# A change to a kernel

A Trainium2 kernel in raw Bass. Each change is traced through the code before it is run; then its result is given, and at the end why.

## The inputs

From the reference program:

~~~python
kernel_name = 'mk_conv_preact_d2_conv_nchw256_r2_8e9379'
~~~

The reference program's inputs, by name, type and shape:

~~~text
x: float32 [16, 128, 32, 32]
L0_conv_router_w: float32 [8, 256]
L0_conv_fused_w: float32 [1024, 16, 3, 3]
L0_conv_shared_w: float32 [128, 16, 1, 1]
L0_conv_gn_shared_g: float32 [128]
L0_conv_gn_shared_b: float32 [128]
L0_conv_expert_g: float32 [8, 128]
L0_conv_expert_b: float32 [8, 128]
L1_conv_qkv_w: float32 [384, 128]
L1_conv_qkv_b: float32 [384]
L1_conv_proj_w: float32 [128, 128]
L1_conv_proj_b: float32 [128]
L1_conv_cpb_w1: float32 [128, 2]
L1_conv_cpb_b1: float32 [128]
L1_conv_cpb_w2: float32 [8, 128]
L1_conv_dw_w: float32 [128, 1, 7, 7]
~~~

## The kernel

This version passes the check below. Parts that the changes do not touch are left out, as marked.

~~~python
from contextlib import ExitStack
import concourse.bass as bass
from concourse import mybir
F32 = mybir.dt.float32
F16 = mybir.dt.float16
BF16 = mybir.dt.bfloat16
I32 = mybir.dt.int32
U32 = mybir.dt.uint32
ALU = mybir.AluOpType
ACT = mybir.ActivationFunctionType
AX = mybir.AxisListType
B, C, H, W = 16, 128, 32, 32
PIX = H * W
HALF = PIX // 2
E = 8
TOP = 2
QD = 32
Q = C // QD
HEADS, HD = 8, 16
WS = 8
TOK = WS * WS
ROWS = H // WS
WROW = PIX // ROWS
PAIRS = (PIX // TOK) // 2
PAD = 3
HP = H + 2 * PAD
DWK = 7
TAP_RING = 3
HANK = 64
SLOT = B * HP
EPS = 1e-5
BN = float(1.0 / (1.0 + 1e-5) ** 0.5)
REL = 2 * WS - 1
GC = C // E
SH = 2 * 3 * GC
WPAD = W + 2
RUN = H * WPAD + W
WQ, WK, WV, WP, WSH = (C * n for n in range(5))
RWM = 5 * C
RWS = RWM + E
CW2 = RWS + E
EXG = CW2 + HEADS
EXB = EXG + E
VEC = EXB + E
SHG, SHB, BQ, BK, BV, BP = range(VEC, VEC + 6)
WCOLS = VEC + 6
AV4, AV16, OM = 0, C, 2 * C
PM = 2 * C + QD
CCOLS = PM + 2
ID, ID2, SEL, EYE, ONE, TBL = 0, C, 2 * C, 2 * C + 4 * C, 2 * C + 4 * C + B, 2 * C + 4 * C + B + C
TABLE = WS * REL * WS
TCOLS = TBL + TABLE
G_CONV, G_QKV, G_IMAGE = 6, 8, 16
SM_SETUP, SM_IMAGE = 4, PAIRS + 2
P_QK = 2
P_Y = 3
P_SILU = 5
P_X = 5
SEMS = """
w_loaded x_loaded0 x_loaded1 x_loaded2 x_loaded3
setup_dve setup_act setup_pe setup_pool
xin_loaded xn_saved rows_loaded xn_done chosen chosen_w g_ready
y_copied bn_done aggr_done squares_done sums_done sm_ready setup_read group_read group_square group_var
rstd_done coef_scale coef_shift coefs_done silu_done sum_shared sum_first xr_done
xw_done xr_saved x1_loaded q_hi k_hi q_lo k_lo q_saved k_split k_saved stacked0 stacked1
v_done v_turned v_hi vt_done vt_saved vp_done s_ready s_max mx_done c_hi c_lo ct_done st_ready exp_done pv_done
recip_done o_done acc_done acc_saved
tap_zero tap_loaded0 tap_loaded1 tap_loaded2 tap_hi tap_lo tap_ready dw_ready dw_copied pe_turned acc_loaded out_done stored settled_sp settled_pool settled_dve
""".split()
def program(nc, x, wa, wx, dw, l1, cst, tmp, out):
    with ExitStack() as ctx:
        def sb(name, shape, dt=F32):
            return ctx.enter_context(nc.sbuf_tensor(name, shape, dt))
        def bank(name):
            return ctx.enter_context(nc.psum_tensor(name, [C, 512], F32))
        vt = sb("vt", [C, QD * SLOT])
        vt16 = vt[:, :].bitcast(F16).rearrange("p (i b c y) -> p i b c y", i=2, b=B, c=QD)
        pe_t = vt[:, :].rearrange("p (i b c y) -> p i b c y", i=2, b=B, c=QD)[:, :, :, :, 0:H // 2]
        vst = sb("vst", [C, 2, QD, HP], F16)
        xall = vt[:, 0:B * PIX].rearrange("p (b n) -> p b n", b=B)
        xsh = sb("xsh", [SH, TOP, H + 1, WPAD])
        y = sb("y", [C, 3, PIX])
        tc = y[:, :, :].rearrange("p k n -> p (k n)")
        xin = sb("xin", [C, PIX])
        xn = sb("xn", [C, H + 2, WPAD])
        xr = sb("xr", [C, PIX])
        x1 = sb("x1", [C, PIX])
        xw = sb("xw", [C, PIX])
        vn = sb("vn", [C, PIX])
        vtmp = sb("vtmp", [C, PIX])
        o = sb("o", [C, PIX])
# ... lines 92 to 97 left out
        TAPS = 2 * DWK * 2 * QD
# ... lines 99 to 101 left out
        vp = sb("vp", [C, 2 * PAIRS, Q, QD])
        wsel = sb("wsel", [SH, TOP, 2 * C])
        w = sb("w", [C, WCOLS])
        cc = sb("cc", [C, CCOLS])
# ... lines 106 to 126 left out
        ct = sb("ct", [C, C], BF16)
        btot = sb("btot", [C, 1])
        sst = sb("sst", [C, 2 * B, 6])
        smv = sb("smv", [C, B, 2])
# ... lines 131 to 138 left out
        hb = o[:, 0:TABLE]
        free = [y[:, n, :] for n in range(3)] + [xin[:, :], xr[:, :], x1[:, :], xw[:, :], o[:, :]]
        free += [t[:, :, :].rearrange("p t n -> p (t n)").bitcast(F32) for t in (qhl, khl)]
        free.append(pt[:, :, :, :, :].rearrange("p s w i n -> p (s w i n)"))
# ... lines 143 to 148 left out
        sbk = [bank("s0"), bank("s1")]
        tbk = [bank("t0"), bank("t1")]
        pvb = bank("pv")
        sm = bank("sm")
        smb = sm[:, :].bitcast(BF16)
        xs = nc.dram_tensor("xs", [C, (H + 2) * WPAD], F32).ap()
        sq_d = nc.dram_tensor("sq_d", [2, C, PIX], F16).ap()
        sk_d = nc.dram_tensor("sk_d", [2, C, 2 * PIX], F16).ap()
        acc_d = nc.dram_tensor("acc_d", [B, C, PIX], F32).ap()
        sem = {n: ctx.enter_context(nc.semaphore(n)) for n in SEMS}
        tap_loaded = [sem[f"tap_loaded{n}"] for n in range(TAP_RING)]
        stacked = [sem["stacked0"], sem["stacked1"]]
        x_loaded = [sem[f"x_loaded{n}"] for n in range(4)]
        def use_base(b):
            last = isinstance(b, int) and b == B - 1
            return 2 * G_CONV + G_QKV + G_IMAGE * b - (G_CONV if last else 0)
        def conv_use(j):
            if isinstance(j, int) and j < 2:
                return (G_CONV + G_QKV) * j
            return use_base(j - 2)
        def qkv_use(j):
            if isinstance(j, int) and j == 0:
                return G_CONV
            last = isinstance(j, int) and j == B - 1
            return use_base(j - 1) + (0 if last else G_CONV)
        def proj_use(b):
            if isinstance(b, int) and b >= B - 2:
                return use_base(b) + (G_QKV if b == B - 2 else 0)
            return use_base(b) + G_CONV + G_QKV
        LAST_USE = proj_use(B - 1) + 2
        def small_slots(b):
            names = [f"max{p}" for p in range(PAIRS)]
            if not (isinstance(b, int) and b >= B - 2):
                names.insert(P_Y + 1, "gn_y")
                names.append("gn_x")
            return {n: k for k, n in enumerate(names)}
        def sm_use(b, name):
            before = SM_IMAGE * b - (2 if isinstance(b, int) and b == B - 1 else 0)
            return SM_SETUP + 5 + small_slots(b)[name] + before
        def images(eng, step):
            step(0, True, True, True)
            with eng.Fori(1, B - 3) as b:
                step(b, True, True, True)
            step(B - 3, True, True, False)
            step(B - 2, True, False, False)
            step(B - 1, False, False, False)
        block = ctx.enter_context(nc.Block())
        @block.sync
        def _(sp):
            xb = x.rearrange("b c h w -> c b (h w)")
            sp.dma_start(w[:, :], wa).then_inc(sem["w_loaded"], 16)
            sp.dma_start(cc[:, :], cst).then_inc(sem["w_loaded"], 16)
            sp.dma_start(tc[:, 0:TCOLS], tmp).then_inc(sem["w_loaded"], 16)
            sp.dma_start(l1s[:, :], l1).then_inc(sem["w_loaded"], 16)
            for n in range(4):
                sp.dma_start(xall[:, 4 * n:4 * n + 4, :], xb[:, 4 * n:4 * n + 4, :]).then_inc(x_loaded[n], 16)
            def save_qk(j):
                sp.wait_ge(sem["q_lo"], 2 * j + 2)
                sp.sem_inc(sem["settled_sp"], 1)
                if not (isinstance(j, int) and j == 0):
                    sp.wait_ge(sem["stacked1"], 96 * j)
                    sp.sem_inc(sem["settled_sp"], 1)
                sp.dma_start(sq_d.rearrange("t c n -> c t n"), qhl[:, :, :]).then_inc(sem["q_saved"], 16)
                sp.wait_ge(sem["k_split"], j + 1)
                sp.sem_inc(sem["settled_sp"], 1)
                sp.dma_start(sk_d.rearrange("t c n -> c t n"),
                             kpar[:, :, :, :, :].rearrange("p t w a m -> p t (w a m)")).then_inc(sem["k_saved"], 16)
            def stack_qk(j, half):
                if half == 0:
# ... lines 218 to 220 left out
                    sp.sem_inc(sem["settled_sp"], 1)
                if not (isinstance(j, int) and j == 0):
                    sp.wait_ge(sem["st_ready"], PAIRS * (j - 1) + PAIRS // 2 * (half + 1))
                    sp.sem_inc(sem["settled_sp"], 1)
                n, m = HALF * half, 2 * HALF * half
                for part, t in enumerate((0, 1, 0)):
                    sp.dma_start(qs[QD * part:QD * part + QD, :, n:n + HALF],
                                 sq_d[t, :, n:n + HALF].rearrange("(i c) n -> c i n", i=Q)).then_inc(stacked[half], 16)
                for part, t in enumerate((0, 0, 1)):
                    sp.dma_start(ks[QD * part:QD * part + QD, :, m:m + 2 * HALF],
                                 sk_d[t, :, m:m + 2 * HALF].rearrange("(i c) n -> c i n", i=Q)).then_inc(stacked[half], 16)
            def image_acc(b):
                return acc_d[b] if isinstance(b, int) else acc_d[bass.ds(b, 1)].rearrange("b c n -> c (b n)")
            def save_xr(j):
                sp.wait_ge(sem["xr_done"], j + 1)
                sp.sem_inc(sem["settled_sp"], 1)
                sp.dma_start(image_acc(j), xr[:, :]).then_inc(sem["xr_saved"], 16)
            def load_x1(b):
                sp.wait_ge(sem["acc_saved"], 16 * b)
                sp.sem_inc(sem["settled_sp"], 1)
                sp.wait_ge(sem["xr_saved"], 16 * b + 16)
                sp.sem_inc(sem["settled_sp"], 1)
                sp.dma_start(x1[:, :], image_acc(b)).then_inc(sem["x1_loaded"], 16)
            def place_v(b):
                sp.wait_ge(sem["vt_done"], b + 1)
                sp.sem_inc(sem["settled_sp"], 1)
                images16 = vt[:, :].bitcast(F16).rearrange("p (i n) -> p i n", i=2)
                for part in range(2):
                    for i in range(2):
                        dst = images16[C // 2 * part:C // 2 * (part + 1), i, bass.ds(b * QD * HP, QD * HP)]
                        src = vst[C // 2 * i:C // 2 * (i + 1), part, :, :].rearrange("p c y -> p (c y)")
                        sp.dma_start(dst, src).then_inc(sem["vt_saved"], 16)
            def load_taps(c):
                if c == 0:
                    sp.wait_ge(sem["tap_zero"], 1)
                if c >= TAP_RING:
                    sp.wait_ge(sem["tap_lo"], c - TAP_RING + 1)
                for m in range(2):
                    src = bass.AP(dw.tensor, (QD * m + c) * 2 * DWK * HANK, [[1, QD], [HANK, 2 * DWK], [1, QD]])
                    dst = taps[QD * m:QD * m + QD, c % TAP_RING, :].rearrange("p (r x) -> p r x", x=2 * QD)
                    sp.dma_start(dst[:, :, QD * m:QD * m + QD], src).then_inc(tap_loaded[c % TAP_RING], 16)
            def save_acc(b):
                sp.wait_ge(sem["acc_done"], 2 * b + 2)
                sp.sem_inc(sem["settled_sp"], 1)
                sp.dma_start(image_acc(b), x1[:, :]).then_inc(sem["acc_saved"], 16)
            def step(b, has1, has2, has3):
                place_v(b)
                load_x1(b)
                if has1:
                    save_qk(b + 1)
                    stack_qk(b + 1, 0)
                if has2:
                    save_xr(b + 2)
                if has1:
                    stack_qk(b + 1, 1)
                else:
                    for c in range(TAP_RING):
                        load_taps(c)
# ... lines 279 to 292 left out
        def _(pool):
# ... lines 294 to 303 left out
            def choose(j):
                if isinstance(j, int) and j == 0:
                    pool.wait_ge(sem["setup_dve"], 31)
                    pool.wait_ge(sem["setup_pool"], 2)
                else:
                    pool.wait_ge(sem["g_ready"], conv_use(j - 1) + G_CONV)
                    pool.wait_ge(sem["coefs_done"], j)
                pool.sem_inc(sem["settled_pool"], 1)
                nc.gpsimd.tensor_copy(gb[:, 0, 0:1], w[:, SHG:SHG + 1])
                nc.gpsimd.tensor_copy(gb[:, 1, 0:1], w[:, SHB:SHB + 1])
                for k in range(TOP):
                    e = pool.value_load(rnum[0:1, bass.ds(4 * j + 2 + k, 1)], min_val=0, max_val=E - 1)
                    pool.dma_start(wsel[:, k, :], wx[bass.ds(e, 1)].rearrange("e p n -> p (e n)")
# ... lines 317 to 320 left out
            def load_x(j):
                if not (isinstance(j, int) and j == 0):
                    pool.wait_ge(sem["sum_shared"], j)
                    pool.sem_inc(sem["settled_pool"], 1)
                src = x[j] if isinstance(j, int) else x[bass.ds(j, 1)]
                src = src.rearrange("c h w -> c (h w)") if isinstance(j, int) else src.rearrange("b c h w -> c (b h w)")
                pool.dma_start(xin[:, :], src).then_inc(sem["xin_loaded"], 16)
            def load_rows(j):
                pool.wait_ge(sem["xn_saved"], 16 * j + 16)
                pool.sem_inc(sem["settled_pool"], 1)
                for k in range(TOP):
                    e = pool.value_load(rnum[0:1, bass.ds(4 * j + 2 + k, 1)], min_val=0, max_val=E - 1)
                    size = (H + 2) * WPAD
                    for s in range(2):
                        src = bass.AP(xs.tensor, e * (GC * size) + s * WPAD, [[1, 3], [size, GC], [1, RUN]])
                        dst = xsh[SH // 2 * s:SH // 2 * (s + 1), k, :, :].rearrange("p h w -> p (h w)")[:, 0:RUN]
                        pool.dma_start(dst, src).then_inc(sem["rows_loaded"], 16)
            def rsqrt(j, n, count):
                pool.wait_ge(sem["group_var"], 2 * j + n + 1)
                nc.gpsimd.tensor_tensor(rstd[:, 0:count], var[:, 0:count], power[:, 0, 0:count],
                                        ALU.pow).then_inc(sem["rstd_done"], 1)
            def step(b, has1, has2, has3):
                pool.wait_ge(sem["v_turned"], b + 1)
                pool.sem_inc(sem["settled_pool"], 1)
# ... lines 345 to 377 left out
        def _(act):
            act.wait_ge(sem["setup_pe"], 1)
            act.activation(hb[:, 0:TABLE // 2], tbk[0][:, 0:TABLE // 2], ACT.Silu, scale=BN)
            act.activation(hb[:, TABLE // 2:], sbk[0][:, 0:TABLE // 2], ACT.Silu, scale=BN).then_inc(sem["setup_act"], 1)
            act.wait_ge(sem["setup_pe"], 2)
            act.activation(xw[:, 0:512], tbk[1][:, :], ACT.Sigmoid, scale=BN).then_inc(sem["setup_act"], 1)
            for n in range(2):
                act.wait_ge(sem["setup_dve"], (14, 19)[n])
                act.activation(rs[:, 8:16], rs[:, 0:8], ACT.Exp, bias=rs[:, 16:17],
                               accum_out=rs[:, 17:18]).then_inc(sem["setup_act"], 1)
            def normalise(j):
# ... lines 389 to 393 left out
                else:
                    act.wait_ge(sem["xn_saved"], 16 * j)
                    act.wait_ge(sem["g_ready"], conv_use(j - 1) + G_CONV)
                    sc, sh = gn0[:, 0, bass.ds(j, 1)], gn0[:, 1, bass.ds(j, 1)]
                act.activation(xn[:, 1:H + 1, 1:W + 1], xin[:, :].rearrange("p (y x) -> p y x", x=W), ACT.Identity, bias=sh, scale=sc).then_inc(sem["xn_done"], 1)
                act.wait_ge(sem["xn_done"], j + 1)
                if not (isinstance(j, int) and j == 0):
                    act.wait_ge(sem["rows_loaded"], 32 * TOP * j)
                act.dma_start(xs, xn[:, :, :].rearrange("p h w -> p (h w)")).then_inc(sem["xn_saved"], 16)
            def copy_y(j, k):
                u = conv_use(j)
                if k == 0:
                    if isinstance(j, int) and j == 0:
                        act.wait_ge(sem["setup_dve"], 33)
                    else:
                        act.wait_ge(sem["xr_done"], j)
                for h in range(2):
                    act.wait_ge(sem["g_ready"], u + 2 * k + h + 1)
                    act.activation(y[:, k, h * HALF:(h + 1) * HALF], g[h][:, :],
                                   ACT.Identity).then_inc(sem["y_copied"], 1)
            def silu(j, k):
                act.wait_ge(sem["coefs_done"], j + 1)
                act.activation(y[:, k, :], y[:, k, :], ACT.Silu, bias=coef[:, 1, k:k + 1],
                               scale=coef[:, 0, k:k + 1]).then_inc(sem["silu_done"], 1)
            def window(j):
                act.wait_ge(sem["coef_shift"], 2 * j + 2)
                if not (isinstance(j, int) and j == 0):
                    act.wait_ge(sem["g_ready"], qkv_use(j - 1) + G_QKV)
                else:
                    act.wait_ge(sem["setup_dve"], 33)
                src = xr[:, :].rearrange("p (wy r wx c) -> p wy r wx c", wy=ROWS, r=WS, wx=ROWS)
                dst = xw[:, :].rearrange("p (wy wx r c) -> p wy r wx c", wy=ROWS, r=WS, wx=ROWS)
                for wy in range(ROWS):
                    last = act.activation(dst[:, wy], src[:, wy], ACT.Identity, bias=coef2[:, 1:2],
                                          scale=coef2[:, 0:1])
                last.then_inc(sem["xw_done"], 1)
            def high_qk(b, n):
                dst, col, used, each, hi = ((qhl, BQ, "q_saved", 16, "q_hi"), (khl, BK, "k_split", 1, "k_hi"))[n]
                act.wait_ge(sem[used], each * b)
                for h in range(2):
                    act.wait_ge(sem["g_ready"], qkv_use(b) + 2 * n + h + 1)
                    act.activation(dst[:, 0, h * HALF:(h + 1) * HALF], g[h][:, :], ACT.Identity,
                                   bias=w[:, col:col + 1]).then_inc(sem[hi], 1)
            def v_out(b):
                u = qkv_use(b)
                act.wait_ge(sem["v_turned"], b)
                for h in range(2):
                    act.wait_ge(sem["g_ready"], u + 4 + h + 1)
                    act.activation(vn[:, h * HALF:(h + 1) * HALF], g[h][:, :], ACT.Identity,
                                   bias=w[:, BV:BV + 1]).then_inc(sem["v_done"], 1)
                act.wait_ge(sem["pv_done"], PAIRS * b)
                for h in range(2):
                    act.wait_ge(sem["g_ready"], u + 6 + h + 1)
                    for par in range(2):
                        rows = slice(TOK * par, TOK * par + TOK)
                        act.activation(vp[rows, PAIRS * h:PAIRS * (h + 1), :, HD * par:HD * par + HD],
                                       g[h][rows, :].rearrange("p (w i c) -> p w i c", w=PAIRS, i=Q),
                                       ACT.Identity).then_inc(sem["vp_done"], 1)
            def exponential(b, p):
                s = PAIRS * b + p
                act.wait_ge(sem["st_ready"], s + 1)
                act.wait_ge(sem["pv_done"], PAIRS * b + max(p - 1, 0))
                act.activation(pt[:, p % 2].rearrange("p w i n -> p (w i n)"), tbk[p % 2][:, :],
                               ACT.Exp).then_inc(sem["exp_done"], 1)
            def step(b, has1, has2, has3):
                if has2:
                    copy_y(b + 2, 0)
# ... lines 461 to 493 left out
            def pe_out(c):
                act.wait_ge(sem["dw_ready"], c + 1)
                act.activation(pe_t[:, :, :, c, :], (sbk + tbk)[c % 4][:, :].rearrange("p (b h y) -> p h b y", h=2, b=B),
                               ACT.Identity).then_inc(sem["dw_copied"], 1)
            for c in range(QD):
                if c == 1:
                    act.wait_ge(sem["acc_saved"], 16 * B)
                if c % 2:
                    act.dma_start(acc[c // 2], acc_d[c // 2]).then_inc(sem["acc_loaded"], 16)
# ... lines 503 to 511 left out
        def _(dve):
            v = nc.vector
            step_no = [0]
            def link(ins):
                step_no[0] += 1
                ins.then_inc(sem["setup_dve"], 1)
                dve.wait_ge(sem["setup_dve"], step_no[0])
# ... lines 519 to 581 left out
            dve.wait_ge(sem["sm_ready"], 4)
            v.tensor_tensor(btot[:, :], sm[:, 0:1], w[:, BP:BP + 1], ALU.add).then_inc(sem["setup_read"], 1)
            dve.wait_ge(sem["setup_read"], 4)
            link(v.tensor_scalar(w[:, BQ:BQ + 1], w[:, BQ:BQ + 1], HD ** -0.5, None, ALU.mult))
            def group_sums(j, n, count):
                v.tensor_tensor(sq[:, 0:count], mv[:, 0:count, 0], mv[:, 0:count, 0],
                                ALU.mult).then_inc(sem["squares_done"], 1)
                dve.wait_ge(sem["squares_done"], 2 * j + n + 1)
                v.tensor_tensor(mv[:, 0:count, 1], mv[:, 0:count, 1], sq[:, 0:count],
                                ALU.add).then_inc(sem["sums_done"], 1)
            def group_variance(j, n, count, use):
                dve.wait_ge(sem["sm_ready"], use)
                v.tensor_copy(gs[:, 0:count, :].rearrange("p k t -> p (k t)"),
                              sm[:, 0:2 * count]).then_inc(sem["group_read"], 1)
                dve.wait_ge(sem["group_read"], 2 * j + n + 1)
                v.tensor_tensor(sq[:, 0:count], gs[:, 0:count, 0], gs[:, 0:count, 0],
                                ALU.mult).then_inc(sem["group_square"], 1)
                dve.wait_ge(sem["group_square"], 2 * j + n + 2)
                v.scalar_tensor_tensor(out=var[:, 0:count], in0=gs[:, 0:count, 1], scalar=EPS,
                                       in1=sq[:, 0:count], op0=ALU.add,
                                       op1=ALU.subtract).then_inc(sem["group_var"], 1)
            def y_stats(j, k):
                for h in range(2):
                    dve.wait_ge(sem["y_copied"], 6 * j + 2 * k + h + 1)
                    last = v.bn_stats(st[:, 2 * k + h, :], y[:, k, h * HALF:(h + 1) * HALF])
                if k == 2:
                    last.then_inc(sem["bn_done"], 1)
# ... lines 609 to 615 left out
            def y_coefs(j):
                dve.wait_ge(sem["rstd_done"], 2 * j + 1)
                dve.wait_ge(sem["chosen"], j + 1)
                if not (isinstance(j, int) and j == 0):
                    dve.wait_ge(sem["silu_done"], 3 * j)
                v.tensor_tensor(coef[:, 0, :], rstd[:, :], gb[:, 0, :], ALU.mult).then_inc(sem["coef_scale"], 1)
                dve.wait_ge(sem["coef_scale"], 2 * j + 1)
                v.tensor_tensor(shift[:, :], gs[:, :, 0], coef[:, 0, :], ALU.mult).then_inc(sem["coef_shift"], 1)
                dve.wait_ge(sem["coef_shift"], 2 * j + 1)
                v.tensor_tensor(coef[:, 1, :], gb[:, 1, :], shift[:, :], ALU.subtract).then_inc(sem["coefs_done"], 1)
            def residual(j, part):
                wk = [(route[:, j, k:k + 1] if isinstance(j, int)
                       else route[:, :, :].rearrange("p b t -> p (b t)")[:, bass.ds(4 * j + k, 1)]) for k in range(TOP)]
                if part == 0:
                    dve.wait_ge(sem["silu_done"], 3 * j + 1)
                    if not (isinstance(j, int) and j == 0):
                        dve.wait_ge(sem["xr_saved"], 16 * j)
                        dve.wait_ge(sem["xw_done"], j)
                    v.tensor_tensor(xr[:, :], y[:, 0, :], xin[:, :], ALU.add).then_inc(sem["sum_shared"], 1)
                    return
                if part == 1:
                    dve.wait_ge(sem["silu_done"], 3 * j + 2)
                    dve.wait_ge(sem["sum_shared"], j + 1)
                    v.scalar_tensor_tensor(out=xr[:, :], in0=y[:, 1, :], scalar=wk[0], in1=xr[:, :],
                                           op0=ALU.mult, op1=ALU.add).then_inc(sem["sum_first"], 1)
                    return
                dve.wait_ge(sem["silu_done"], 3 * j + 3)
                dve.wait_ge(sem["sum_first"], j + 1)
# ... lines 644 to 646 left out
                for h in range(2):
                    last = v.bn_stats(st[:, h, :], xr[:, h * HALF:(h + 1) * HALF])
                last.then_inc(sem["bn_done"], 1)
                dve.wait_ge(sem["bn_done"], 2 * j + 2)
# ... lines 651 to 654 left out
            def x_coefs(j):
                dve.wait_ge(sem["rstd_done"], 2 * j + 2)
                v.tensor_copy(coef2[:, 0:1], rstd[:, 0:1]).then_inc(sem["coef_scale"], 1)
                v.scalar_tensor_tensor(out=coef2[:, 1:2], in0=gs[:, 0, 0:1], scalar=-1.0, in1=rstd[:, 0:1],
                                       op0=ALU.mult, op1=ALU.mult).then_inc(sem["coef_shift"], 1)
            def maxima(b, p):
                s = PAIRS * b + p
                dve.wait_ge(sem["s_ready"], s + 1)
                v.tensor_reduce(mx[:, :], sbk[p % 2][:, :].rearrange("p (h m) -> p h m", h=HEADS), AX.X,
                                ALU.max).then_inc(sem["s_max"], 1)
                dve.wait_ge(sem["s_max"], s + 1)
                v.tensor_copy(cm[:, 0:HEADS], mx[:, :]).then_inc(sem["c_hi"], 1)
                dve.wait_ge(sem["c_hi"], s + 1)
                v.tensor_tensor(cm[:, HEADS:2 * HEADS], mx[:, :], cm[:, 0:HEADS], ALU.subtract).then_inc(sem["c_lo"], 1)
            def outputs(b, r):
                n = ROWS * b + r
                dve.wait_ge(sem["pv_done"], PAIRS * b + 2 * r + 2)
                v.reciprocal(rec[:, :], pvb[:, WROW:2 * WROW]).then_inc(sem["recip_done"], 1)
                dve.wait_ge(sem["recip_done"], n + 1)
                if r == 0 and not (isinstance(b, int) and b == 0):
                    dve.wait_ge(sem["acc_done"], 2 * b)
                v.tensor_tensor(o[:, r * WROW:(r + 1) * WROW].rearrange("p (r x c) -> p x r c", r=WS, x=ROWS),
                                pvb[:, 0:WROW].rearrange("p (x r c) -> p x r c", r=WS, x=ROWS),
                                rec[:, :].rearrange("p (x r c) -> p x r c", r=WS, x=ROWS),
                                ALU.mult).then_inc(sem["o_done"], 1)
            def low_qk(b, n):
                dst, col, hi, lo = ((qhl, BQ, "q_hi", "q_lo"), (khl, BK, "k_hi", "k_lo"))[n]
                for h in range(2):
                    part = slice(h * HALF, (h + 1) * HALF)
                    dve.wait_ge(sem[hi], 2 * b + h + 1)
                    v.scalar_tensor_tensor(out=dst[:, 1, part], in0=g[h][:, :], scalar=w[:, col:col + 1],
                                           in1=dst[:, 0, part], op0=ALU.add, op1=ALU.subtract
                                           ).then_inc(sem[lo], 1)
            def part_k(b):
                dve.wait_ge(sem["k_lo"], 2 * b + 2)
                dve.wait_ge(sem["k_saved"], 16 * b)
                for t in range(2):
                    for par in range(2):
                        last = v.tensor_scalar(kpar[:, t, :, par, :], khl[:, t, :].rearrange("p (w m) -> p w m", m=TOK),
                                               cc[:, PM + par:PM + par + 1], None, ALU.mult)
                last.then_inc(sem["k_split"], 1)
            def turn_v(b):
                dve.wait_ge(sem["v_done"], 2 * b + 2)
                dve.wait_ge(sem["vt_done"], b)
                v.transpose(vtmp[:, :].rearrange("p (c y) -> p y c", c=QD),
                            vn[:, :].rearrange("p (y x) -> p y x", x=W)[:, :, ::-1]).then_inc(sem["v_turned"], 1)
            def step(b, has1, has2, has3):
                for p in range(PAIRS):
# ... lines 703 to 705 left out
                    v.tensor_copy(ct[0:2 * HEADS, :], smb[0:2 * HEADS, 0:C]).then_inc(sem["ct_done"], 1)
                    if p < PAIRS - 1:
                        maxima(b, p + 1)
                    if p % 2 == 0 and p:
                        outputs(b, p // 2 - 1)
                    if has2 and p == TOP + 1:
                        y_stats(b + 2, TOP)
                    if has1 and p in (P_QK, P_QK + 1):
                        low_qk(b + 1, p - P_QK)
                    if has2 and p == P_Y:
                        group_variance(b + 2, 0, 3, sm_use(b, "gn_y"))
                    if has2 and p == P_Y:
                        y_coefs(b + 2)
                    if has2 and p < TOP:
                        y_stats(b + 2, p)
                    if has1 and p == P_QK + 2:
                        part_k(b + 1)
                    if has2 and p in range(P_X, P_X + 3):
                        residual(b + 2, p - P_X)
                if has1:
                    maxima(b + 1, 0)
                outputs(b, ROWS - 1)
                if has2:
                    group_variance(b + 2, 1, 1, sm_use(b, "gn_x"))
                u = proj_use(b)
                for h in range(2):
                    dve.wait_ge(sem["g_ready"], u + h + 1)
                    dve.wait_ge(sem["x1_loaded"], 16 * b + 16)
                    part = slice(h * HALF, (h + 1) * HALF)
                    v.scalar_tensor_tensor(out=x1[:, part], in0=g[h][:, :], scalar=btot[:, 0:1], in1=x1[:, part],
                                           op0=ALU.add, op1=ALU.add).then_inc(sem["acc_done"], 1)
                if has1:
                    turn_v(b + 1)
                if has2:
                    x_coefs(b + 2)
            for k in range(3):
                y_stats(0, k)
            group_variance(0, 0, 3, SM_SETUP + 1)
            y_coefs(0)
            residual(0, 0)
            residual(0, 1)
            residual(0, 2)
            group_variance(0, 1, 1, SM_SETUP + 2)
            x_coefs(0)
            low_qk(0, 0)
            low_qk(0, 1)
            part_k(0)
            turn_v(0)
            for k in range(3):
                y_stats(1, k)
            group_variance(1, 0, 3, SM_SETUP + 3)
            y_coefs(1)
            residual(1, 0)
            residual(1, 1)
# ... lines 760 to 772 left out
            def turn_back(b):
                dve.wait_ge(sem["dw_copied"], QD)
                if b >= 2:
                    dve.wait_ge(sem["g_ready"], LAST_USE + 2 * (b - 1))
                dst = (vn, vtmp)[b % 2][:, :].rearrange("p (i y x) -> p i y x", i=2, x=W)
                for half in range(2):
                    last = v.transpose(dst[:, half], pe_t[:, half, b].rearrange("p c y -> p y c"))
                last.then_inc(sem["pe_turned"], 1)
            turn_back(0)
            dve.wait_ge(sem["acc_loaded"], 16 * B)
            for b in range(B):
                if b + 1 < B:
                    turn_back(b + 1)
                for h in range(2):
                    dve.wait_ge(sem["g_ready"], LAST_USE + 2 * b + h + 1)
                    part = slice(h * HALF, (h + 1) * HALF)
                    v.tensor_tensor(acc[b][:, part], g[h][:, :], acc[b][:, part], ALU.add).then_inc(sem["out_done"], 1)
        @block.tensor
        def _(pe):
            mm = nc.tensor.matmul
            pe.wait_ge(sem["w_loaded"], 64)
            for n, bk in enumerate((tbk[0], sbk[0])):
                at = TBL + n * TABLE // 2
                last = mm(bk[:, 0:TABLE // 2], l1s[:, :], tc[0:3, at:at + TABLE // 2], start=True, stop=True)
            last.then_inc(sem["setup_pe"], 1)
            pe.wait_ge(sem["setup_act"], 1)
            for m in range(TOK):
                at = (WS - 1 - m % WS) * REL * WS + (WS - 1 - m // WS) * WS
                for part in range(2):
                    last = mm(tbk[1][TOK * part:TOK * part + TOK, HEADS * m:HEADS * m + HEADS],
                              hb[:, at:at + TOK], w[:, CW2:CW2 + HEADS], start=True, stop=True)
            last.then_inc(sem["setup_pe"], 1)
            pe.wait_ge(sem["setup_dve"], 7)
            mm(sm[:, 0:2 * B], cc[:, AV4:AV4 + C], sgs[:, :, :].rearrange("p b t -> p (b t)"), start=True,
               stop=True).then_inc(sem["sm_ready"], 1)
            pe.wait_ge(sem["setup_dve"], 11)
            mm(sm[0:B, 0:E], smv[:, :, 0], w[:, RWM:RWM + E], start=True, stop=False)
            mm(sm[0:B, 0:E], smv[:, :, 1], w[:, RWS:RWS + E], start=False, stop=True).then_inc(sem["sm_ready"], 1)
            pe.wait_ge(sem["setup_dve"], 28)
            mm(sm[:, 0:4 * B], tc[0:B, ONE:ONE + C], rb[:, :, :].rearrange("p b t -> p (b t)"), start=True,
               stop=True).then_inc(sem["sm_ready"], 1)
            pe.wait_ge(sem["setup_read"], 3)
            mm(sm[:, 0:1], w[:, WP:WP + C], w[:, BV:BV + 1], start=True, stop=True).then_inc(sem["sm_ready"], 1)
            pe.wait_ge(sem["setup_dve"], 34)
            def convolve(j, k):
                first = isinstance(j, int) and j == 0
                if k == 0:
                    pe.wait_ge(sem["xn_done"], j + 1)
                    for h in range(2):
                        if isinstance(j, int) and j == 1:
                            pe.wait_ge(sem["vp_done"], 2 * h + 2)
                        elif isinstance(j, int) and j == 2:
                            pe.wait_ge(sem["y_copied"], G_CONV + 2 * TOP + h + 1)
                        elif not first:
                            pe.wait_ge(sem["acc_done"], 2 * (j - 3) + h + 1)
                        mm(g[h][:, :], w[:, WSH:WSH + C], xn[:, 1 + 16 * h:17 + 16 * h, 1:W + 1], start=True,
                           stop=True).then_inc(sem["g_ready"], 1)
                    return
                if k == 1:
                    pe.wait_ge(sem["rows_loaded"], 32 * TOP * (j + 1))
                    pe.wait_ge(sem["chosen_w"], 16 * TOP * (j + 1))
                for h in range(2):
                    pe.wait_ge(sem["y_copied"], 6 * j + 2 * (k - 1) + h + 1)
                    for dy in range(2):
                        last = mm(g[h][:, :], wsel[:, k - 1, C * dy:C * dy + C],
                                  xsh[:, k - 1, dy + 16 * h:dy + 16 * h + 16, 0:W], start=(dy == 0), stop=(dy == 1))
                    last.then_inc(sem["g_ready"], 1)
            def average(j, n, count, col, maxima=0):
                pe.wait_ge(sem["sums_done"], 2 * j + n + 1)
                if n or not (isinstance(j, int) and j == 0):
                    pe.wait_ge(sem["group_read"], 2 * j + n)
                pe.wait_ge(sem["ct_done"], maxima)
                mm(sm[:, 0:2 * count], cc[:, col:col + C], mv[:, 0:count, :].rearrange("p k t -> p (k t)"),
                   start=True, stop=True).then_inc(sem["sm_ready"], 1)
            def project_qk(b, n):
                if n == 0:
                    pe.wait_ge(sem["xw_done"], b + 1)
                    if isinstance(b, int) and b == B - 1:
                        pe.wait_ge(sem["acc_done"], 2 * (b - 2) + 2)
                    elif isinstance(b, int) and b == 0:
                        pe.wait_ge(sem["y_copied"], G_CONV)
                    else:
                        pe.wait_ge(sem["y_copied"], G_CONV * b + 2 * G_CONV)
                for h in range(2):
                    if n:
                        pe.wait_ge(sem["q_lo"], 2 * b + h + 1)
                    mm(g[h][:, :], w[:, (WQ, WK)[n]:(WQ, WK)[n] + C], xw[:, h * HALF:(h + 1) * HALF], start=True,
                       stop=True).then_inc(sem["g_ready"], 1)
            def project_v(b):
                nat = xw[:, :].rearrange("p (wy wx r c) -> p wy r wx c", wy=ROWS, r=WS, wx=ROWS)
                for h in range(2):
                    pe.wait_ge(sem["k_lo"], 2 * b + h + 1)
                    for k in range(2):
                        last = mm(g[h][:, k * WROW:(k + 1) * WROW], w[:, WV:WV + C], nat[:, 2 * h + k],
                                  start=True, stop=True)
                    last.then_inc(sem["g_ready"], 1)
            def project_vt(b):
                wv = w[:, WV:WV + C].rearrange("p (i t c) -> p t i c", i=Q, t=2)
                for h in range(2):
                    pe.wait_ge(sem["v_done"], 2 * b + h + 1)
                    for n in range(PAIRS):
                        win = PAIRS * h + n
                        for par in range(2):
                            last = mm(g[h][TOK * par:TOK * par + TOK, n * TOK:n * TOK + TOK],
                                      xw[:, win * TOK:win * TOK + TOK], wv[:, par], start=True, stop=True)
                    last.then_inc(sem["g_ready"], 1)
            def scores(b, p):
                s = PAIRS * b + p
                if p == 0:
                    pe.wait_ge(sem["stacked0"], 96 * b + 96)
                if p == PAIRS // 2:
                    pe.wait_ge(sem["stacked1"], 96 * b + 96)
                pe.wait_ge(sem["s_max"], PAIRS * b + max(p - 1, 0))
                bk = sbk[p % 2]
                mm(bk[:, :], ident2[:, :], bias[:, :], start=True, stop=False, skip_group_check=True)
                for i in range(Q):
                    for n in range(2):
                        at = (2 * p + n) * TOK
                        last = mm(bk[TOK * n:TOK * n + TOK, C * i:C * i + C], qs[0:3 * QD, i, at:at + TOK],
                                  ks[0:3 * QD, i, 2 * at:2 * at + C], start=False, stop=(i == Q - 1), skip_group_check=True)
                last.then_inc(sem["s_ready"], 1)
            def turned_scores(b, p):
                s = PAIRS * b + p
                pe.wait_ge(sem["exp_done"], PAIRS * b + max(p - 1, 0))
                bk = tbk[p % 2][:, :].rearrange("p (w i n) -> p i w n", w=2, i=Q)
                for i in range(Q):
                    mm(bk[:, i], bias[:, C * i:C * i + C], ident2[:, :], start=(i == 0), stop=False,
                       skip_group_check=True)
                for i in range(Q):
                    for n in range(2):
                        at = (2 * p + n) * TOK
                        mm(bk[:, i, n], ks[0:3 * QD, i, 2 * at:2 * at + C], qs[0:3 * QD, i, at:at + TOK],
                           start=False, stop=False, skip_group_check=True)
                pe.wait_ge(sem["ct_done"], s + 1)
                for i in range(Q):
                    last = mm(bk[:, i], sel[:, C * i:C * i + C], ct[:, :], start=False, stop=(i == Q - 1),
                              skip_group_check=True)
                last.then_inc(sem["st_ready"], 1)
            def values(b, p):
                s = PAIRS * b + p
                pe.wait_ge(sem["exp_done"], s + 1)
                if p == 0:
                    pe.wait_ge(sem["vp_done"], 4 * b + 4)
                if p % 2 == 0:
                    pe.wait_ge(sem["o_done"], ROWS * b + p // 2)
                at = (p % 2) * 2 * TOK
                for n in range(2):
                    for i in range(Q):
                        mm(pvb[QD * i:QD * i + QD, at + n * TOK:at + n * TOK + TOK], vp[:, 2 * p + n, i, :],
                           pt[:, p % 2, n, i, :], start=True, stop=True)
                for i in range(Q):
                    last = mm(pvb[QD * i:QD * i + QD, WROW + at:WROW + at + 2 * TOK], cc[:, OM:OM + QD],
                              pt[:, p % 2, :, i, :], start=True, stop=True)
                last.then_inc(sem["pv_done"], 1)
            def turn_maxima(b, p, has2):
                pe.wait_ge(sem["c_lo"], PAIRS * b + p + 1)
                pe.wait_ge(sem["ct_done"], PAIRS * b + p)
                pe.wait_ge(sem["group_read"], min(2 * b + 4, 2 * B) if isinstance(b, int) and not has2
                           else 2 * b + 4 + (p > P_Y))
                nc.tensor.transpose(smb[0:2 * HEADS, 0:C], cm[:, :], identb[:, :]).then_inc(sem["sm_ready"], 1)
            def step(b, has1, has2, has3):
                if has2:
                    convolve(b + 2, 0)
                for p in range(PAIRS):
                    if p + 1 < PAIRS:
                        scores(b, p + 1)
                    turn_maxima(b, p, has2)
                    if p:
                        values(b, p - 1)
                    turned_scores(b, p)
                    if has2 and p < TOP:
                        convolve(b + 2, p + 1)
                    if has1 and p in (P_QK, P_QK + 1):
                        project_qk(b + 1, p - P_QK)
                    if has2 and p == P_Y:
                        average(b + 2, 0, 3, AV16, PAIRS * b + p + 1)
                if has1:
                    project_v(b + 1)
                    scores(b + 1, 0)
                values(b, PAIRS - 1)
                if has2:
                    average(b + 2, 1, 1, AV4, PAIRS * (b + 1))
                if has1:
                    project_vt(b + 1)
                pe.wait_ge(sem["o_done"], ROWS * b + ROWS)
                for h in range(2):
                    if has1:
                        pe.wait_ge(sem["vp_done"], 4 * (b + 1) + 2 * h + 2)
                    else:
                        pe.wait_ge(sem["acc_done"], 2 * (B - 2) + h + 1)
                    mm(g[h][:, :], w[:, WP:WP + C], o[:, h * HALF:(h + 1) * HALF], start=True,
                       stop=True).then_inc(sem["g_ready"], 1)
            for k in range(3):
                convolve(0, k)
            average(0, 0, 3, AV16)
            average(0, 1, 1, AV4)
            project_qk(0, 0)
            project_qk(0, 1)
            project_v(0)
            project_vt(0)
            for k in range(3):
                convolve(1, k)
            average(1, 0, 3, AV16)
            average(1, 1, 1, AV4)
            scores(0, 0)
            images(pe, step)
            for c in range(QD):
                pe.wait_ge(sem["tap_ready"], c + 1)
                if c >= 4:
                    pe.wait_ge(sem["dw_copied"], c - 3)
                elif c == 0:
                    pe.wait_ge(sem["vt_saved"], 64 * B)
                bk = (sbk + tbk)[c % 4]
                tap = taps16[:, c % TAP_RING, :, :].rearrange("p t (i d m) -> p t i d m", i=2, d=DWK)
                for dy in range(DWK):
                    for t in range(2):
                        for i in range(2):
                            last = mm(bk[C // 2 * i:C // 2 * (i + 1), :], tap[:, t, i, dy, :],
                                      vt16[:, i, :, c, dy:dy + H], start=(dy == 0 and t == 0),
                                      stop=(dy == DWK - 1 and t == 1))
                last.then_inc(sem["dw_ready"], 1)
            for b in range(B):
                pe.wait_ge(sem["pe_turned"], b + 1)
                for h in range(2):
                    if b:
                        pe.wait_ge(sem["out_done"], 2 * (b - 1) + h + 1)
                    else:
                        pe.wait_ge(sem["acc_done"], 2 * (B - 1) + h + 1)
                    mm(g[h][:, :], w[:, WP:WP + C], (vn, vtmp)[b % 2][:, h * HALF:(h + 1) * HALF], start=True,
                       stop=True).then_inc(sem["g_ready"], 1)
def _lay_out(np, a):
    f = np.float32
    g = C // HEADS
    t = np.ascontiguousarray
    qkv = a["L1_conv_qkv_w"]
    shared = np.zeros((C, C), f)
    for n in range(HEADS):
# ... lines 1010 to 1044 left out
    tmp[2, TBL:] = 1.0
    return {"wa": wa, "wx": wx, "dw": dw, "l1": l1, "cst": cst, "tmp": tmp}
def kernel(**inputs):
    import numpy as np
# ... lines 1049 to 1053 left out
    args = {k: nc.dram_tensor(k, v.shape, mybir.dt.from_np(v.dtype), kind="ExternalInput").ap()
            for k, v in arrays.items()}
    out = nc.dram_tensor("out", (B, C, H, W), F32, kind="ExternalOutput").ap()
    program(nc, args["x"], args["wa"], args["wx"], args["dw"], args["l1"], args["cst"], args["tmp"], out)
    r = run(nc, [arrays], core_ids=[0])
    return r.results[0]["out"]
~~~

## The check

Each version is built for the chip and then run in the instruction-level simulator with its race detector on. The run must end, and the outputs must be finite and agree with the reference within bounds. A version can fail by a data race, a semaphore race, a deadlock, NaN or inf, wrong values, a read of memory that it has not written, or a refusal by the build. The simulator fills memory that was never written with NaN and refuses most reads of bytes that still belong to an earlier tile.

## Change 1, to the kernel above

~~~diff
--- before.py
+++ after.py
@@ -50,7 +50,7 @@
 ID, ID2, SEL, EYE, ONE, TBL = 0, C, 2 * C, 2 * C + 4 * C, 2 * C + 4 * C + B, 2 * C + 4 * C + B + C
 TABLE = WS * REL * WS
 TCOLS = TBL + TABLE
-G_CONV, G_QKV, G_IMAGE = 6, 8, 16
+G_CONV, G_QKV, G_IMAGE = 6, 8, 14
 SM_SETUP, SM_IMAGE = 4, PAIRS + 2
 P_QK = 2
 P_Y = 3
@@ -64,7 +64,7 @@
 rstd_done coef_scale coef_shift coefs_done silu_done sum_shared sum_first xr_done
 xw_done xr_saved x1_loaded q_hi k_hi q_lo k_lo q_saved k_split k_saved stacked0 stacked1
 v_done v_turned v_hi vt_done vt_saved vp_done s_ready s_max mx_done c_hi c_lo ct_done st_ready exp_done pv_done
-recip_done o_done acc_done acc_saved
+recip_done o_done proj_ready acc_done acc_saved
 tap_zero tap_loaded0 tap_loaded1 tap_loaded2 tap_hi tap_lo tap_ready dw_ready dw_copied pe_turned acc_loaded out_done stored settled_sp settled_pool settled_dve
 """.split()
 def program(nc, x, wa, wx, dw, l1, cst, tmp, out):
@@ -171,11 +171,7 @@
                 return G_CONV
             last = isinstance(j, int) and j == B - 1
             return use_base(j - 1) + (0 if last else G_CONV)
-        def proj_use(b):
-            if isinstance(b, int) and b >= B - 2:
-                return use_base(b) + (G_QKV if b == B - 2 else 0)
-            return use_base(b) + G_CONV + G_QKV
-        LAST_USE = proj_use(B - 1) + 2
+        LAST_USE = use_base(B - 1)
         def small_slots(b):
             names = [f"max{p}" for p in range(PAIRS)]
             if not (isinstance(b, int) and b >= B - 2):
@@ -727,12 +723,11 @@
                 outputs(b, ROWS - 1)
                 if has2:
                     group_variance(b + 2, 1, 1, sm_use(b, "gn_x"))
-                u = proj_use(b)
-                for h in range(2):
-                    dve.wait_ge(sem["g_ready"], u + h + 1)
+                for h in range(2):
+                    dve.wait_ge(sem["proj_ready"], 2 * b + h + 1)
                     dve.wait_ge(sem["x1_loaded"], 16 * b + 16)
                     part = slice(h * HALF, (h + 1) * HALF)
-                    v.scalar_tensor_tensor(out=x1[:, part], in0=g[h][:, :], scalar=btot[:, 0:1], in1=x1[:, part],
+                    v.scalar_tensor_tensor(out=x1[:, part], in0=tbk[h][:, :], scalar=btot[:, 0:1], in1=x1[:, part],
                                            op0=ALU.add, op1=ALU.add).then_inc(sem["acc_done"], 1)
                 if has1:
                     turn_v(b + 1)
@@ -819,12 +814,10 @@
                 if k == 0:
                     pe.wait_ge(sem["xn_done"], j + 1)
                     for h in range(2):
-                        if isinstance(j, int) and j == 1:
-                            pe.wait_ge(sem["vp_done"], 2 * h + 2)
-                        elif isinstance(j, int) and j == 2:
+                        if isinstance(j, int) and j == 2:
                             pe.wait_ge(sem["y_copied"], G_CONV + 2 * TOP + h + 1)
                         elif not first:
-                            pe.wait_ge(sem["acc_done"], 2 * (j - 3) + h + 1)
+                            pe.wait_ge(sem["vp_done"], 4 * (j - 1) + 2 * h + 2)
                         mm(g[h][:, :], w[:, WSH:WSH + C], xn[:, 1 + 16 * h:17 + 16 * h, 1:W + 1], start=True,
                            stop=True).then_inc(sem["g_ready"], 1)
                     return
@@ -848,7 +841,7 @@
                 if n == 0:
                     pe.wait_ge(sem["xw_done"], b + 1)
                     if isinstance(b, int) and b == B - 1:
-                        pe.wait_ge(sem["acc_done"], 2 * (b - 2) + 2)
+                        pe.wait_ge(sem["vp_done"], 4 * (b - 1) + 4)
                     elif isinstance(b, int) and b == 0:
                         pe.wait_ge(sem["y_copied"], G_CONV)
                     else:
@@ -894,6 +887,8 @@
             def turned_scores(b, p):
                 s = PAIRS * b + p
                 pe.wait_ge(sem["exp_done"], PAIRS * b + max(p - 1, 0))
+                if p < 2 and not (isinstance(b, int) and b == 0):
+                    pe.wait_ge(sem["acc_done"], 2 * b - 1 + p)
                 bk = tbk[p % 2][:, :].rearrange("p (w i n) -> p i w n", w=2, i=Q)
                 for i in range(Q):
                     mm(bk[:, i], bias[:, C * i:C * i + C], ident2[:, :], start=(i == 0), stop=False,
@@ -956,12 +951,8 @@
                     project_vt(b + 1)
                 pe.wait_ge(sem["o_done"], ROWS * b + ROWS)
                 for h in range(2):
-                    if has1:
-                        pe.wait_ge(sem["vp_done"], 4 * (b + 1) + 2 * h + 2)
-                    else:
-                        pe.wait_ge(sem["acc_done"], 2 * (B - 2) + h + 1)
-                    mm(g[h][:, :], w[:, WP:WP + C], o[:, h * HALF:(h + 1) * HALF], start=True,
-                       stop=True).then_inc(sem["g_ready"], 1)
+                    mm(tbk[h][:, :], w[:, WP:WP + C], o[:, h * HALF:(h + 1) * HALF], start=True,
+                       stop=True).then_inc(sem["proj_ready"], 1)
             for k in range(3):
                 convolve(0, k)
             average(0, 0, 3, AV16)
@@ -982,6 +973,8 @@
                     pe.wait_ge(sem["dw_copied"], c - 3)
                 elif c == 0:
                     pe.wait_ge(sem["vt_saved"], 64 * B)
+                elif c == 2:
+                    pe.wait_ge(sem["acc_done"], 2 * B)
                 bk = (sbk + tbk)[c % 4]
                 tap = taps16[:, c % TAP_RING, :, :].rearrange("p t (i d m) -> p t i d m", i=2, d=DWK)
                 for dy in range(DWK):
~~~

### Trace

1. Hunks in order:
   - `G_IMAGE` goes from 16 to 14. This moves every `g_ready` target made by `use_base`, `conv_use`, `qkv_use` and `LAST_USE`.
   - Semaphore `proj_ready` is added.
   - `proj_use` is removed, and `LAST_USE = use_base(B - 1)`.
   - DVE accumulation waits on `proj_ready` at `2 * b + h + 1` and reads `tbk[h]` instead of `g[h]`.
   - `convolve(j, 0)`: the case j == 1 is dropped, j == 2 is kept, and the rest wait on `vp_done` at `4 * (j - 1) + 2 * h + 2` instead of `acc_done`.
   - `project_qk(B - 1, 0)` waits on `vp_done` at `4 * (b - 1) + 4`.
   - `turned_scores` gains a wait on `acc_done` at `2 * b - 1 + p` for p < 2, b > 0, guarding banks `tbk[0]` and `tbk[1]`.
   - The projection matmul writes `tbk[h]`, increments `proj_ready`, and loses its `vp_done` / `acc_done` waits.
   - The tap loop waits at c == 2 for `acc_done` at `2 * B`.

2. Do the `g_ready` counts still match? The PE prologue gives conv(0) 6, qkv(0) 8 and conv(1) 6, so 20, which is `2 * G_CONV + G_QKV`. A full step gives conv(b+2) 6 and qkv(b+1) 8, so 14. `use_base(14)` = 20 + 196 = 216. Step 14 has no convolution and adds 8, so 224. `use_base(15)` = 20 + 210 - 6 = 224. Step 15 adds none, so `LAST_USE` = 224 and the final products start at 225. Within a step, conv(b+2) occupies the first six and qkv(b+1) the next eight, as `conv_use` and `qkv_use` state. The counts agree.

3. `proj_ready`: the only increments printed are on the projection matmuls, one per half, two per image. Image 0 gives 1 and 2, image 7 gives 15 and 16, image 15 gives 31 and 32. DVE waits on `2 * b + h + 1`, the same numbers. The increment sits on the matmul itself, which is the completion signal that the Trainium skill asks for on PSUM. DVE takes one PSUM tensor input (`tbk[h]`) with x1 and btot in SBUF, which is legal.

4. Can the projection overwrite `tbk` while ACT still reads it? Before it, PE runs `values(b, PAIRS - 1)`, which has `pe.wait_ge(sem["exp_done"], s + 1)` with s = 8b + 7. So all eight exponentials of image b have completed, p = 6 from `tbk[0]` and p = 7 from `tbk[1]`. The next writer of these banks is `turned_scores(b + 1, 0)`. For b + 1 = 1 it waits for `acc_done` at 1, and at p = 1 for 2, exactly the two halves of image 0. For image 8 they are 15 and 16. That closes both directions.

5. Tap loop: c = 0 and 1 use `sbk`, while c = 2 uses `tbk[0]` and waits for `acc_done` at 32, which covers both halves of image 15. c = 3 follows in PE order. The `elif` chain reaches c == 2 because `c >= 4` and `c == 0` are false. Nothing open here.

6. `convolve(j, 0)` now carries its own guard on `g`. How many increments does `vp_done` receive per image? `v_out(b)` prints `for h in range(2)` and inside it `for par in range(2)` with `.then_inc(sem["vp_done"], 1)`, so four per image. The unchanged `values` wait, `4 * b + 4`, agrees. After image n the value is 4n + 4, and half h of image n is finished at 4n + 2h + 2.

7. First trips of that wait.
   - j = 0: `first`, no wait.
   - j = 1 (prologue, after `project_vt(0)`): 4·0 + 2h + 2 = 2, 4. Image 0 supplies 4, so it passes, and the numbers equal the removed special case.
   - j = 2 (step 0): waits on `y_copied` at 6 + 4 + h + 1 = 11, 12, the last copies of convolution 1. This is unchanged.
   - j = 3 (step 1, first trip of `eng.Fori(1, B - 3)`): `j = b + 2` is not a Python int, so the `elif not first` arm applies. The targets are 4·2 + 2h + 2 = 10 and 12.

8. What can `vp_done` be at j = 3? `project_vt` ran for image 0 in the prologue and for image 1 in step 0, through `project_vt(b + 1)`. That is 8 increments. Which later matmul would supply the ninth and tenth? They belong to image 2, half 0. `v_out(2)` must pass `act.wait_ge(sem["g_ready"], u + 6 + h + 1)` with u = `qkv_use(2)` = `use_base(1)` + 6 = 34 + 6 = 40, so 47 for half 0.

9. `g_ready` when PE stands at the start of step 1: 20 from the prologue and 14 from step 0, so 34. The next increment on it is the very matmul of `convolve(3, 0)` behind the wait. `project_vt(2)` comes at the end of step 1, in the same PE program. PE therefore waits for `vp_done` 10, ACT needs `g_ready` 47, and `g_ready` cannot leave 34.

10. Could the order in the `Fori` put `project_vt(2)` ahead? `step` begins with `if has2: convolve(b + 2, 0)`, and the semaphore wait blocks the PE sequence. The pull-ahead that the Trainium skill describes for TensorE concerns LDWEIGHTS and leaves matmuls in program order, so it supplies no completion of a later matmul. Could an unseen part of `step` add to `vp_done`? The passing version relied on `vp_done` at `4 * (b + 1) + 2 * h + 2` at the end of step b, which treats image b + 1 as adding exactly four. No printed line adds more.

11. The offset itself: convolution j in step j - 2 follows the vt projection of image j - 2, since step j - 3 projects image j - 2. Its increments end at 4(j - 2) + 4. The printed expression asks for image j - 1, right only for j = 1, where the prologue order differs. At j = 8 it asks for 30 while 28 is the most available; at j = 15, for 58 against 56. The miss repeats for every j from 3.

12. `project_qk(15, 0)` asks for 4·14 + 4 = 60. Image 14 was projected in step 13, so 60 is reachable, and the last `g` readers before it are those copies. This wait is sound by itself. In the final product loop the `acc_done` waits at b = 0, for 31 and 32, lie after step 15 and cannot cause a cycle.

13. Does anything fail before step 1? Step 0 runs convolve(2), the scores, the projection into `tbk` and its DVE read under `proj_ready` 1 and 2, all ordered by steps 3 and 4. `turned_scores(0, p)` takes no new wait. `low_qk` and the copies of `g` keep their counts from step 2. The omitted lines of `normalise` and `step` are not judged. No earlier race, NaN or illegal operand appears.

14. Weighing: the bank move, the new semaphore and the recount hold. The `vp_done` target in `convolve` is one image too high for j ≥ 3 and is certain on every schedule. The expected result is that PE stops at the first loop trip waiting for 10 with 8 available, the other engines then starve, and the run hangs.

Verdict before the run: it deadlocks (chance of passing: 3 in 100).

### Result

The version deadlocked.

~~~text
DeadlockException: Deadlock detected!
simulate(): machine quiescent with 11 timeline(s) still parked — deadlock:
  Core 0: ACT waits for PE, PE waits for ACT.
  The program has branches, so an instruction said to be still to come may never run.
  Core 0: ACT is stuck at I-1299 (Activation, kernel.py:408): g_ready (Sem115) is 34 and must be >= 35. PE I-3922 (Matmult, kernel.py:821) would add 1, but PE is stuck at it; 67 more instructions would add to it.
  Core 0: PE is stuck at I-3922 (Matmult, kernel.py:821): vp_done (Sem151) is 8 and must be >= 10. ACT I-1448 (Activation, kernel.py:445) would add 1, but comes 71 instructions after I-1299, where ACT is stuck; 11 more instructions would add to it.
  Core 0: DVE is stuck at I-2282 (RegisterAlu, just before kernel.py:702): sm_ready (Sem121) is 18 and must be >= 19. PE I-3948 (Matmult, kernel.py:927) would add 1, but comes 16 instructions after I-3922, where PE is stuck; 35 more instructions would add to it.
  Core 0: SP is stuck at I-190 (EventSemaphore, just before kernel.py:207): q_lo (Sem139) is 4 and must be >= 6. DVE I-2359 (TensorScalarPtr, kernel.py:681) would add 1, but comes 33 instructions after I-2282, where DVE is stuck; 5 more instructions would add to it.
  Core 0: PL is stuck at I-945 (TensorTensor, kernel.py:336): gr
~~~

## Trying a fix

Steps 8, 9 and 11 found it: PE stands at line 821 with `vp_done` 8 of 10, while ACT needs `g_ready` 35 and has 34. For j of 3 and more the last users of `g` belong to image j - 2; only j = 1 needs image 0. No other printed `vp_done` target has the slip.

~~~diff
--- before.py
+++ after.py
@@ -815,8 +815,10 @@
                     pe.wait_ge(sem["xn_done"], j + 1)
                     for h in range(2):
-                        if isinstance(j, int) and j == 2:
+                        if isinstance(j, int) and j == 1:
+                            pe.wait_ge(sem["vp_done"], 2 * h + 2)
+                        elif isinstance(j, int) and j == 2:
                             pe.wait_ge(sem["y_copied"], G_CONV + 2 * TOP + h + 1)
                         elif not first:
-                            pe.wait_ge(sem["vp_done"], 4 * (j - 1) + 2 * h + 2)
+                            pe.wait_ge(sem["vp_done"], 4 * (j - 2) + 2 * h + 2)
                         mm(g[h][:, :], w[:, WSH:WSH + C], xn[:, 1 + 16 * h:17 + 16 * h, 1:W + 1], start=True,
                            stop=True).then_inc(sem["g_ready"], 1)
~~~

At j = 3 the targets become 6 and 8, which image 1 supplies, and at j = 15 they become 54 and 56, which image 13 supplies. Each still covers both copies out of its half of `g`, so the new matmul cannot overtake them. The loop was never run past its first trip, so a hidden fault in the `tbk` handover or the new counts could show. The recounted `acc_done` and `proj_ready` waits close both directions, which leaves mainly the left-out lines as risk. Chance of passing: 91 in 100.

The patched version passed the check.

The run confirms the `vp_done` targets together with the new counts and the handover of `tbk` through all images; the patched version was not run on a chip. The patch cures the fault. Its targets are the lowest that cover both copies out of each half of `g`, so it adds no needless order and gives up no part of the change. No other printed place needs mending. The untouched hunks were tested only together.

## Why change 1 failed

The rule comes from the code: a wait cannot depend on work queued behind it on the same engine. Before the change, the projection closing step b waited on `vp_done` at `4 * (b + 1) + 2 * h + 2`, and the next convolution waited on `acc_done` for that projection. A chip would hang too (not run); the Trainium skill on debugging hangs lists unsatisfiable semaphore waits among the usual causes.

The trace in hindsight. Steps 7 to 9 decided it and hold, and step 11 named the right image. Step 1 says too much in that `G_IMAGE` moves every `g_ready` target: `use_base(0)` stays 20, and so `conv_use(0)` to `conv_use(2)`, `qkv_use(0)` and `qkv_use(1)` keep their values. The verdict does not rest on it. The doubt in step 10, whether unseen lines add to `vp_done`, is settled up to the stop by the value that the message reports. The pass of the patched version, which changes only the waits of `convolve(j, 0)`, agrees with steps 2 to 5 and 12: the bank move, the recount and the guards at `turned_scores` and c == 2 hold together in the simulator.

To carry over. When a cross-engine wait inside a software-pipelined step is retargeted, write down which image's increments the waiting engine has already made possible at that point, separately for the prologue and for the first loop trip. An index offset that fits the prologue order can ask the loop for work queued behind the wait.
